# Software-pipelining rework of the prologue and tail of a five-engine macaron block kernel: early FFN-up products, regrouped layer-norm statistics, new PSUM banks for the last chunk

A Trainium2 kernel in raw Bass, reviewed for correctness before it was run.

## The reference

~~~python
import numpy as np
import jax
import jax.numpy as jnp
def _softmax(x, axis=-1):
    return jax.nn.softmax(x, axis=axis)
def _gelu(x):
    return jax.nn.gelu(x, approximate=True)
def _silu(x):
    return jax.nn.silu(x)
def _sigmoid(x):
    return jax.nn.sigmoid(x)
def _layernorm(x, axis=-1, eps=1e-05):
    m = jnp.mean(x, axis=axis, keepdims=True)
    v = jnp.var(x, axis=axis, keepdims=True)
    return (x - m) / jnp.sqrt(v + eps)
def _scatter_add(tgt, idx, src, axis=0):
    return tgt.at[idx].add(src)
def _segment_sum(src, seg, n):
    return jax.ops.segment_sum(src, seg, n)
kernel_name = 'mk_macaron_d1_jaxref_r8_6b26a0'
def setup_inputs(seed: int=0):
    np.random.seed(seed)
    _w = jnp.asarray
    def _L0_attn_setup():
        import jax, jax.numpy as jnp
        import numpy as np
        HEADS = 8
        BLOCK = 32
        key = jax.random.key(seed)
        ks = jax.random.split(key, 4)
        b, n, d, f = (4, 512, 128, 128)
        x = jax.random.normal(ks[0], (b, n, d), dtype=jnp.float32)
        w_qkv = jax.random.normal(ks[1], (3 * d, d), dtype=jnp.float32) * d ** (-0.5)
        w_out = jax.random.normal(ks[2], (d, d), dtype=jnp.float32) * d ** (-0.5)
        b_out = jnp.zeros((d,), dtype=jnp.float32)
        proj = jax.random.normal(ks[3], (HEADS, d // HEADS, f), dtype=jnp.float32) * (d // HEADS) ** (-0.5)
        return {'x': x, 'w_qkv': w_qkv, 'w_out': w_out, 'b_out': b_out, 'proj': proj}
    _L0_attn_in = _L0_attn_setup()
    def _L0_ffn_setup():
        import jax, jax.numpy as jnp
        import numpy as np
        HIDDEN = 128
        INTER = 512
        key = jax.random.key(seed)
        k1, k2, k3, k4, k5 = jax.random.split(key, 5)
        hidden_states = jax.random.normal(k1, (4, 256, HIDDEN), dtype=jnp.float32)
        W1 = jax.random.normal(k2, (HIDDEN, INTER), dtype=jnp.float32) * (1.0 / np.sqrt(HIDDEN))
        b1 = jax.random.normal(k3, (INTER,), dtype=jnp.float32) * 0.02
        W2 = jax.random.normal(k4, (INTER, HIDDEN), dtype=jnp.float32) * (1.0 / np.sqrt(INTER))
        b2 = jax.random.normal(k5, (HIDDEN,), dtype=jnp.float32) * 0.02
        return {'hidden_states': hidden_states, 'W1': W1, 'b1': b1, 'W2': W2, 'b2': b2}
    _L0_ffn_in = _L0_ffn_setup()
    _d = {'L0_attn_x': _L0_attn_in['x'], 'L0_attn_w_qkv': _L0_attn_in['w_qkv'], 'L0_attn_w_out': _L0_attn_in['w_out'], 'L0_attn_b_out': _L0_attn_in['b_out'], 'L0_attn_proj': _L0_attn_in['proj'], 'L0_ffn_W1': _L0_ffn_in['W1'], 'L0_ffn_b1': _L0_ffn_in['b1'], 'L0_ffn_W2': _L0_ffn_in['W2'], 'L0_ffn_b2': _L0_ffn_in['b2']}
    _x0 = _d['L0_attn_x']
    _d['L0_attn_x'] = jax.random.normal(jax.random.fold_in(jax.random.key(seed), 1), (4, 512, 128), dtype=_x0.dtype)
    del _x0
    return _d
def reference(L0_attn_x, L0_attn_w_qkv, L0_attn_w_out, L0_attn_b_out, L0_attn_proj, L0_ffn_W1, L0_ffn_b1, L0_ffn_W2, L0_ffn_b2):
    def _L0_attn_ref(x, w_qkv, w_out, b_out, proj):
        import jax, jax.numpy as jnp
        import numpy as np
        HEADS = 8
        BLOCK = 32
        b, n, d = x.shape
        h = HEADS
        hd = d // h
        nb = n // BLOCK
        qkv = x @ w_qkv.T
        q, k, v = jnp.split(qkv, 3, axis=-1)
        def to_blocks(t):
            return t.reshape(b, n, h, hd).transpose(0, 2, 1, 3).reshape(b, h, nb, BLOCK, hd)
        q, k, v = (to_blocks(q), to_blocks(k), to_blocks(v))
        qp = jax.nn.elu(jnp.einsum('bhcsd,hdf->bhcsf', q, proj)) + 1.0
        kp = jax.nn.elu(jnp.einsum('bhcsd,hdf->bhcsf', k, proj)) + 1.0
        kv = jnp.einsum('bhcsf,bhcsd->bhcfd', kp, v)
        num = jnp.einsum('bhcsf,bhcfd->bhcsd', qp, kv)
        ksum = kp.sum(axis=3)
        z = 1.0 / (jnp.einsum('bhcsf,bhcf->bhcs', qp, ksum) + 1e-08)
        out = num * z[..., None]
        out = out.reshape(b, h, n, hd).transpose(0, 2, 1, 3).reshape(b, n, d)
        return out @ w_out.T + b_out
    def _L0_ffn_ref(hidden_states, W1, b1, W2, b2):
        import jax, jax.numpy as jnp
        import numpy as np
        HIDDEN = 128
        INTER = 512
        h = jax.nn.relu(jnp.einsum('bsh,hi->bsi', hidden_states, W1) + b1)
        return jnp.einsum('bsi,ih->bsh', h, W2) + b2
    x = L0_attn_x
    x = x + 0.5 * _L0_ffn_ref(_layernorm(x, axis=-1), L0_ffn_W1, L0_ffn_b1, L0_ffn_W2, L0_ffn_b2)
    x = x + _L0_attn_ref(_layernorm(x, axis=-1), L0_attn_w_qkv, L0_attn_w_out, L0_attn_b_out, L0_attn_proj)
    x = x + 0.5 * _L0_ffn_ref(_layernorm(x, axis=-1), L0_ffn_W1, L0_ffn_b1, L0_ffn_W2, L0_ffn_b2)
    return x
_drawn_inputs = setup_inputs
def setup_inputs(seed=0):
    import zlib
    import numpy as np
    out = dict(_drawn_inputs(seed))
    spreads = {'L0_attn_b_out': (0.0, 0.1)}
    factors = {'L0_attn_proj': 4.806, 'L0_ffn_b1': 5.173, 'L0_ffn_b2': 3.11}
    for name, (base, spread) in spreads.items():
        noise = np.random.default_rng([zlib.crc32(name.encode()), seed]).standard_normal(out[name].shape)
        drawn = base * np.exp(spread * noise) if base else spread * noise
        out[name] = jnp.asarray(drawn.astype(out[name].dtype))
    for name, factor in factors.items():
        out[name] = (out[name] * factor).astype(out[name].dtype)
    return out
~~~

## The kernel before

This version passed the check below.

Parts that the change does not touch are left out, as marked.

~~~python
from contextlib import ExitStack
import concourse.bass as bass
from concourse import mybir
F32 = mybir.dt.float32
F32R = mybir.dt.float32r
ALU = mybir.AluOpType
ACT = mybir.ActivationFunctionType
P = 128
D = 128
INTER = 512
NI = INTER // P
HEADS = 8
HD = D // HEADS
F = 128
BLOCK = 32
CHUNK = 512
NT = CHUNK // P
NB = P // BLOCK
VW = HD + 1
ROWS = 4 * HD
HALF = HEADS // 2
GROUP = 2
NG = HEADS // GROUP
FEAT_BUFS = 3
EPS = 1e-5
Z_EPS = 1e-8
def macaron_kernel(nc, x, w_qkv, w_out, b_out, proj, W1, b1, W2, b2, out):
    B, N, _ = x.shape
    NC = B * N // CHUNK
# ... lines 30 to 32 left out
    with ExitStack() as ctx:
        def sb(name, shape, dt=F32):
            return ctx.enter_context(nc.sbuf_tensor(name, shape, dt))
        def sem(name):
            return ctx.enter_context(nc.semaphore(name))
# ... lines 38 to 91 left out
        wide = [ctx.enter_context(nc.psum_tensor(f"wide{i}", [P, 2, CHUNK], F32)) for i in range(2)]
        S = ctx.enter_context(nc.psum_tensor("S", [P, CHUNK], F32))[:, :]
        O = ctx.enter_context(nc.psum_tensor("O", [P, CHUNK], F32))[:, :]
        X = [ctx.enter_context(nc.psum_tensor(f"X{i}", [P, CHUNK], F32))[:, :] for i in range(2)]
# ... lines 96 to 118 left out
        xn_hi = [sem(f"xn_hi{k}") for k in range(3)]
        hidden_ready = [sem(f"hidden_ready{k}") for k in range(2)]
        q_hi_ready = sem("q_hi_ready")
        v_ready = sem("v_ready")
        attnT_ready = sem("attnT_ready")
        stat_part = [sem(f"stat_part{k}") for k in range(3)]
        xn_ready = [sem(f"xn_ready{k}") for k in range(3)]
        xn_lo = [sem(f"xn_lo{k}") for k in range(3)]
        feat_ready = sem("feat_ready")
        z_part = sem("z_part")
        attn_ready = sem("attn_ready")
        x1_ready = sem("x1_ready")
        x2_ready = sem("x2_ready")
        x3_ready = sem("x3_ready")
        k_hi_ready = sem("k_hi_ready")
        qk_lo_ready = sem("qk_lo_ready")
        rstd_ready = [sem(f"rstd_ready{k}") for k in range(3)]
        x_b2_ready = sem("x_b2_ready")
        x1_bout_ready = sem("x1_bout_ready")
        x2_b2_ready = sem("x2_b2_ready")
        W_W1, W_QKV, W_B1, W_W2, W_PROJ, W_OUT, W_BOUT, W_B2, W_ONES = range(9)
        def wait(eng, semaphore, count):
            if not isinstance(count, int) or count > 0:
                eng.wait_ge(semaphore, count)
        TILES = [slice(0, NT // 2), slice(NT // 2, NT)]
        TOKENS = [slice(0, CHUNK // 2), slice(CHUNK // 2, CHUNK)]
        FIRST_NORM_BANKS = [None, X[0], O, S]
        FIRST_SUM_BANKS = [O, S, wide[0][:, 0, :], wide[0][:, 1, :]]
        LAST_SUM_BANKS = [wide[0][:, 0, :], wide[0][:, 1, :], wide[1][:, 0, :], wide[1][:, 1, :]]
        block = ctx.enter_context(nc.Block())
        def schedule(eng, step):
            step(0, ahead=True, ffn_b=False)
            with eng.Fori(1, NC - 1) as c:
                step(c, ahead=True, ffn_b=True)
            step(NC - 1, ahead=False, ffn_b=True)
        @block.sync
        def _(sp):
            def move_qk(c):
                def spread_rows(source, g, first):
                    heads = slice(g * HALF, (g + 1) * HALF)
                    for r in (first, first + 2 * HD):
                        sp.dma_start(qk_packed[r:r + HD, heads, :, :].bitcast(F32),
# ... lines 161 to 169 left out
            def store(c):
                wait(sp, x3_ready, c + 1)
                sp.dma_start(out_chunks[c], x3[:, :, :]).then_inc(stored, 16)
            def step(c, ahead, ffn_b):
                if ahead:
                    move_qk(c + 1)
                if ffn_b:
                    store(c - 1)
            sp.dma_start(x_in[:, 0, :, :], x_chunks[0]).then_inc(x_first, 16)
            sp.dma_start(w1[:, :], W1).then_inc(w_loaded[W_W1], 16)
            sp.dma_start(wqkv_rows[:, :, :], w_qkv.rearrange("(s r) d -> r s d", s=3)).then_inc(w_loaded[W_QKV], 16)
# ... lines 181 to 183 left out
            for r in range(0, ROWS, HD):
                sp.dma_start(proj_rows[r:r + HD, :, :], proj.rearrange("h d f -> d h f")).then_inc(w_loaded[W_PROJ], 16)
            sp.dma_start(x_in[:, 1:, :, :].rearrange("p c t d -> p (c t) d"), x_others).then_inc(x_rest, 16)
            sp.wait_ge(consts, 2)
            sp.dma_start(qk_packed[ROWS:ROWS + 1, :, :, :].bitcast(F32), ones[:, :]).then_inc(w_loaded[W_ONES], 16)
# ... lines 189 to 193 left out
            for g in range(2):
                sp.wait_ge(x3_ready, NC + g)
                sp.dma_start(out_chunks[NC - 1][:, TILES[g], :], x3[:, TILES[g], :]).then_inc(stored, 16)
            sp.wait_ge(stored, 16 * (NC + 1))
        @block.tensor
        def _(pe):
            def turn_normed(k, c, bank, tiles=slice(0, NT)):
                first = NT * c if k == 0 else 0
                for t in range(tiles.start, tiles.stop):
                    wait(pe, xn_ready[k], NT * c + t + 1)
                    mm = pe.transpose(bank[:, t * P:(t + 1) * P], xn[k][:, first + t, :], ident[:, :])
                mm.then_inc(turned[k], 1)
            def split_product(bank, w_hi, w_lo, k, tokens=slice(0, CHUNK)):
                pe.matmul(bank, w_hi, xnT_hi[k][:, tokens], start=True, stop=False)
                pe.matmul(bank, w_lo, xnT_hi[k][:, tokens], start=False, stop=False)
                return pe.matmul(bank, w_hi, xnT_lo[k][:, tokens], start=False, stop=True)
            def ffn_up(k, c, i, bank, tokens=None):
                cols = slice(i * P, (i + 1) * P)
                if tokens is None:
                    tokens = bass.ds(c * CHUNK, CHUNK) if k == 0 else slice(0, CHUNK)
                split_product(bank, w1_hi[:, cols], w1_lo[:, cols], 2 * k, tokens).then_inc(hidden_sum[k], 1)
            def ffn_down(k, call, i, bank, tiles=slice(0, NT)):
                wait(pe, hidden_ready[k], NI * call + i + 1)
                for t in range(tiles.start, tiles.stop):
                    mm = pe.matmul(bank[:, t * D:(t + 1) * D], hidden[k][:, i, t * P:(t + 1) * P], w2[:, i, :],
                                   start=(i == 0 and t == tiles.start),
                                   stop=(i == NI - 1 and t == tiles.stop - 1))
                if i == NI - 1:
                    mm.then_inc(y_sum[k], 1)
            def qk_product(tokens=slice(0, CHUNK)):
                for s in range(2):
                    mm = split_product(wide[0][:, s, tokens], wqk_hi[:, s, :], wqk_lo[:, s, :], 1, tokens)
                    if tokens.stop == CHUNK:
                        mm.then_inc(qk_sum, 1)
            def v_product(tiles=slice(0, NT)):
                for t in range(tiles.start, tiles.stop):
                    bank, tokens = wide[1][:, 0, t * D:(t + 1) * D], slice(t * P, (t + 1) * P)
                    pe.matmul(bank, xnT_hi[1][:, tokens], wv_hi[:, :], start=True, stop=False)
                    pe.matmul(bank, xnT_hi[1][:, tokens], wv_lo[:, :], start=False, stop=False)
                    mm = pe.matmul(bank, xnT_lo[1][:, tokens], wv_hi[:, :], start=False, stop=True)
                if tiles.stop == NT:
                    mm.then_inc(v_sum, 1)
            def feature_product(c, h):
                for s in range(2):
                    mm = pe.matmul(wide[h % 2][:, s, :], proj_packed[:, h, :], qk_packed[:, h, s, :],
                                   start=True, stop=True)
                mm.then_inc(t_sum, 1)
            def first_features(c):
                wait(pe, qk_moved[0], 4 * 16 * (c + 1))
                feature_product(c, 0)
                wait(pe, v_ready, NB * (c + 1))
                feature_product(c, 1)
            def score(c, h):
                g = h // GROUP
                wait(pe, feat_ready, HEADS * c + h + 1)
                if h and h % GROUP == 0:
                    wait(pe, scores_out, NG * c + h // GROUP)
                for t in range(NT):
                    for j in range(NB):
                        tok = slice(t * P + j * BLOCK, t * P + (j + 1) * BLOCK)
                        col = ((h % GROUP) * NT + t) * BLOCK
                        mm = pe.matmul(S[j * BLOCK:(j + 1) * BLOCK, col:col + BLOCK],
# ... lines 256 to 279 left out
                                   attnT[:, t, :, :].rearrange("p j q -> p (j q)"), woutT[:, :],
                                   start=True, stop=True)
                mm.then_inc(out_sum, 1)
            def step(c, ahead, ffn_b):
                if ffn_b:
                    turn_normed(2, c - 1, O)
                if ahead:
                    wait(pe, xn_lo[0], c + 3)
                    ffn_up(0, c + 1, 0, X[0])
                    ffn_up(0, c + 1, 1, X[1])
                    wait(pe, hidden_ready[0], NI * (c + 2) + 1)
                    ffn_up(0, c + 1, 2, X[0])
                wait(pe, feat_ready, HEADS * c + 1)
                feature_product(c, 2)
                if ahead:
                    wait(pe, hidden_ready[0], NI * (c + 2) + 2)
                    ffn_up(0, c + 1, 3, X[1])
                else:
                    wait(pe, xn_lo[2], c)
                    ffn_up(1, c - 1, 0, X[0])
                    ffn_up(1, c - 1, 1, X[1])
                wait(pe, feat_ready, HEADS * c + 2)
                feature_product(c, 3)
                score(c, 0)
                score(c, 1)
                if ahead:
                    wait(pe, hidden_ready[0], NI * (c + 2) + 3)
                    ffn_down(0, c + 2, 0, X[0])
                    ffn_down(0, c + 2, 1, X[0])
                else:
                    wait(pe, hidden_ready[1], NI * (c - 1) + 1)
                    ffn_up(1, c - 1, 2, X[0])
                wait(pe, feat_ready, HEADS * c + 3)
                wait(pe, qk_moved[1], 4 * 16 * (c + 1))
                feature_product(c, 4)
                score(c, 2)
                if ahead:
                    ffn_down(0, c + 2, 2, X[0])
                    ffn_down(0, c + 2, 3, X[0])
                else:
                    wait(pe, hidden_ready[1], NI * (c - 1) + 2)
                    ffn_up(1, c - 1, 3, X[1])
                wait(pe, feat_ready, HEADS * c + 4)
                feature_product(c, 5)
                score(c, 3)
                if ffn_b:
                    wait(pe, xn_lo[2], c)
                mix(c, 0)
                if not ahead:
                    wait(pe, hidden_ready[1], NI * (c - 1) + 3)
                    ffn_down(1, c - 1, 0, X[0])
                wait(pe, feat_ready, HEADS * c + 5)
                feature_product(c, 6)
                score(c, 4)
                mix(c, 1)
                if ahead and ffn_b:
                    ffn_up(1, c - 1, 0, X[1])
                if not ahead:
                    ffn_down(1, c - 1, 1, X[0])
                wait(pe, feat_ready, HEADS * c + 6)
                feature_product(c, 7)
                score(c, 5)
                if ahead:
                    wait(pe, x1_ready, c + 3)
                    if ffn_b:
                        ffn_up(1, c - 1, 1, X[0])
                else:
                    ffn_down(1, c - 1, 2, X[0])
                    ffn_down(1, c - 1, 3, X[0])
                score(c, 6)
                if ahead:
                    if ffn_b:
                        wait(pe, hidden_ready[1], NI * (c - 1) + 1)
                    turn_normed(1, c + 1, X[1])
                    if ffn_b:
                        wait(pe, hidden_ready[1], NI * (c - 1) + 2)
                        ffn_up(1, c - 1, 2, X[0])
                score(c, 7)
                if ahead:
                    wait(pe, feat_ready, HEADS * c + 7)
                    wait(pe, xn_hi[1], c + 3)
                    wait(pe, xn_lo[1], c + 3)
                    qk_product()
                wait(pe, attn_ready, 2 * c + 1)
                mix(c, 2)
                if ahead:
                    if ffn_b:
                        ffn_up(1, c - 1, 3, X[1])
                    wait(pe, feat_ready, HEADS * c + 8)
                    v_product()
                mix(c, 3)
                if ahead and ffn_b:
                    ffn_down(1, c - 1, 0, S)
                    wait(pe, hidden_ready[1], NI * (c - 1) + 3)
                turn_attn(c, X[0] if ahead else X[1])
                if ahead and ffn_b:
                    ffn_down(1, c - 1, 1, S)
                out_product(c, O)
                if ahead:
                    first_features(c + 1)
                    if ffn_b:
                        ffn_down(1, c - 1, 2, S)
                        ffn_down(1, c - 1, 3, S)
            pe.wait_ge(consts, 1)
            pe.wait_ge(w_loaded[W_B1], 16)
            pe.transpose(S[:, 0:NI], b1_rows[:, :], ident[0:NI, 0:NI]).then_inc(w_turned, 1)
            for g in range(2):
                turn_normed(0, 0, X[g][:, :], TILES[g])
            pe.wait_ge(w_loaded[W_QKV], 16)
            for s in range(3):
# ... lines 390 to 394 left out
            for g in range(2):
                wait(pe, xn_lo[0], g + 1)
                for i in range(NI):
                    if g == 1:
                        wait(pe, hidden_ready[0], i + 1)
                    ffn_up(0, 0, i, FIRST_SUM_BANKS[i][:, TOKENS[g]], TOKENS[g])
            for g in range(2):
                for i in range(NI):
                    ffn_down(0, g, i, X[g], TILES[g])
            for g in range(2):
                turn_normed(1, 0, FIRST_SUM_BANKS[g], TILES[g])
            pe.wait_ge(w_split, 8)
            for g in range(2):
                wait(pe, xn_hi[1], g + 1)
                wait(pe, xn_lo[1], g + 1)
                qk_product(TOKENS[g])
            v_product()
            for c in range(1, NC):
                turn_normed(0, c, FIRST_NORM_BANKS[c])
            pe.wait_ge(w_split, 9)
            pe.wait_ge(w_act, 4)
            pe.wait_ge(w_loaded[W_ONES], 32)
            pe.wait_ge(consts, 7)
            first_features(0)
            schedule(pe, step)
            for g in range(2):
                turn_normed(2, NC - 1, X[g], TILES[g])
            for g in range(2):
                wait(pe, xn_lo[2], NC + g)
                for i in range(NI):
                    if g == 1:
                        wait(pe, hidden_ready[1], NI * (NC - 1) + i + 1)
                    ffn_up(1, NC - 1, i, LAST_SUM_BANKS[i][:, TOKENS[g]], TOKENS[g])
            for g in range(2):
                for i in range(NI):
                    ffn_down(1, NC - 1 + g, i, X[g], TILES[g])
        @block.scalar
        def _(act):
            def normed_hi(k, call, bank, tokens=slice(0, CHUNK)):
                wait(act, turned[k], call + 1)
                nc.scalar.copy(xnT_hi[k][:, tokens], bank).then_inc(xn_hi[k], 1)
            def relu(k, call, i, bank, tokens=slice(0, CHUNK)):
                wait(act, hidden_sum[k], NI * call + i + 1)
                nc.scalar.activation(hidden[k][:, i, tokens], bank, ACT.Relu,
                                     bias=b1_cols[:, i:i + 1]).then_inc(hidden_ready[k], 1)
            def exp(c, h):
                wait(act, t_sum, HEADS * c + h + 1)
# ... lines 442 to 454 left out
            def v_copy(c):
                wait(act, v_sum, c + 1)
                wait(act, mixed, NG * c)
                for j in range(NB):
                    rows = slice(j * BLOCK, (j + 1) * BLOCK)
                    nc.scalar.copy(v_blocks[rows, :, :, j, 0:HD].rearrange("p t h d -> p (t h) d"),
                                   wide[1][rows, 0, :].rearrange("p (th d) -> p th d", d=HD)).then_inc(v_ready, 1)
            def attn_copy(c, bank):
                wait(act, attn_turned, c + 1)
                wait(act, out_sum, c)
                nc.scalar.copy(attnT[:, :, :, :].rearrange("p t j q -> p j t q"),
                               bank.rearrange("p (j t q) -> p j t q", j=NB, t=NT)).then_inc(attnT_ready, 1)
            def step(c, ahead, ffn_b):
                if ffn_b:
                    normed_hi(2, c - 1, O)
                if ahead:
                    relu(0, c + 2, 0, X[0])
                    relu(0, c + 2, 1, X[1])
                exp(c, 2)
                if ahead:
                    relu(0, c + 2, 2, X[0])
                else:
                    relu(1, c - 1, 0, X[0])
                exp(c, 3)
                if ahead:
                    relu(0, c + 2, 3, X[1])
                else:
                    relu(1, c - 1, 1, X[1])
                scores_copy(c, 0)
                exp(c, 4)
                if not ahead:
                    relu(1, c - 1, 2, X[0])
                exp(c, 5)
                if not ahead:
                    relu(1, c - 1, 3, X[1])
                scores_copy(c, 1)
                exp(c, 6)
                if ahead and ffn_b:
                    relu(1, c - 1, 0, X[1])
                exp(c, 7)
                scores_copy(c, 2)
                if ahead:
                    if ffn_b:
                        relu(1, c - 1, 1, X[0])
                    normed_hi(1, c + 2, X[1])
                    if ffn_b:
                        relu(1, c - 1, 2, X[0])
                scores_copy(c, 3)
                if ahead:
                    q_hi_copy(c + 1)
                    if ffn_b:
                        relu(1, c - 1, 3, X[1])
                    v_copy(c + 1)
                attn_copy(c, X[0] if ahead else X[1])
                if ahead:
                    exp(c + 1, 0)
# ... lines 511 to 516 left out
            act.wait_ge(w_turned, 1)
            nc.scalar.copy(b1_cols[:, :], S[:, 0:NI]).then_inc(w_act, 1)
            for g in range(2):
                normed_hi(0, g, X[g][:, TOKENS[g]], TOKENS[g])
            act.wait_ge(w_act, 2)
            for g in range(2):
                for i in range(NI):
                    relu(0, g, i, FIRST_SUM_BANKS[i][:, TOKENS[g]], TOKENS[g])
            act.wait_ge(w_loaded[W_PROJ], 16 * 4)
            nc.scalar.copy(proj_round[:, :, :], proj_rows[:, :, :]).then_inc(w_act, 1)
            nc.scalar.copy(proj_packed[0:2 * HD, :, :], proj_rows[0:2 * HD, :, :]).then_inc(w_act, 1)
            for g in range(2):
                normed_hi(1, g, FIRST_SUM_BANKS[g][:, TOKENS[g]], TOKENS[g])
            q_hi_copy(0)
            act.wait_ge(consts, 7)
            v_copy(0)
            for c in range(1, NC):
                normed_hi(0, c + 1, FIRST_NORM_BANKS[c], slice(c * CHUNK, (c + 1) * CHUNK))
            exp(0, 0)
            exp(0, 1)
            schedule(act, step)
            for g in range(2):
                normed_hi(2, NC - 1 + g, X[g][:, TOKENS[g]], TOKENS[g])
            for g in range(2):
                for i in range(NI):
                    relu(1, NC - 1 + g, i, LAST_SUM_BANKS[i][:, TOKENS[g]], TOKENS[g])
        @block.vector
        def _(dve):
            def norm_stats(k, n, src, tiles=slice(0, NT)):
                base = 4 * n
                for t in range(tiles.stop - tiles.start):
                    bn = nc.vector.bn_stats(stats[k][:, tiles.start + t, :], src[:, t, :])
                bn.then_inc(stat_part[k], 1)
                even, odd = stats[k][:, tiles, 0:3], stats[k][:, tiles, 3:6]
                wait(dve, stat_part[k], base + 1)
                nc.vector.tensor_tensor(gap[k][:, tiles], even[:, :, 1], odd[:, :, 1], ALU.subtract)
                nc.vector.tensor_tensor(both[k][:, tiles, :], even[:, :, 1:3], odd[:, :, 1:3], ALU.add).then_inc(stat_part[k], 1)
                wait(dve, stat_part[k], base + 2)
                nc.vector.tensor_tensor(gap_sq[k][:, tiles], gap[k][:, tiles], gap[k][:, tiles], ALU.mult)
                nc.vector.tensor_scalar(mean[k][:, tiles], both[k][:, tiles, 0], 0.5, None, ALU.mult)
                nc.vector.tensor_scalar(spread[k][:, tiles], both[k][:, tiles, 1], 1.0 / D, EPS, ALU.mult, ALU.add).then_inc(stat_part[k], 1)
                wait(dve, stat_part[k], base + 3)
                nc.vector.scalar_tensor_tensor(out=var_eps[k][:, tiles], in0=gap_sq[k][:, tiles], scalar=0.25,
                                               in1=spread[k][:, tiles], op0=ALU.mult, op1=ALU.add).then_inc(stat_part[k], 1)
            def norm_apply(k, n, src, tiles=slice(0, NT)):
                wait(dve, rstd_ready[k], n + 1)
                for t in range(tiles.start, tiles.stop):
                    nc.vector.tensor_scalar(xn[k][:, t, :], src[:, t - tiles.start, :], mean[k][:, t:t + 1],
                                            rstd[k][:, t:t + 1], ALU.subtract, ALU.mult).then_inc(xn_ready[k], 1)
            def normed_lo(k, call, bank, tokens=slice(0, CHUNK)):
                wait(dve, xn_hi[k], call + 1)
                nc.vector.tensor_tensor(xnT_lo[k][:, tokens], bank, xnT_hi[k][:, tokens].bitcast(F32),
                                        ALU.subtract).then_inc(xn_lo[k], 1)
            def feature(c, h):
                wait(dve, exp_done, HEADS * c + h + 1)
                wait(dve, scored, HEADS * c + h + 1 - FEAT_BUFS if h >= FEAT_BUFS else HEADS * c)
                nc.vector.scalar_tensor_tensor(
                    out=feat[:, h % FEAT_BUFS, :, :], in0=expo[:, h % 2, :, :], scalar=1.0,
# ... lines 575 to 590 left out
            def step(c, ahead, ffn_b):
                feature(c, 1)
                if ffn_b:
                    normed_lo(2, c - 1, O)
                for h in range(2, 5):
                    feature(c, h)
# ... lines 597 to 599 left out
                if ahead:
                    norm_stats(1, c + 2, x1)
                else:
                    divide(c, 0)
                feature(c, 6)
                if ahead:
                    norm_apply(1, c + 2, x1)
                feature(c, 7)
                if ahead:
                    normed_lo(1, c + 2, X[1])
                    divide(c, 0)
                    qk_parts(c + 1)
                else:
                    ffn_b_residual(c - 1, X[0])
                divide(c, 1)
                wait(dve, out_sum, c + 1)
                wait(dve, x1_bout_ready, c + 1)
                if ffn_b:
                    wait(dve, x2_b2_ready, c)
                if ahead:
                    add_out_product(slice(0, NT))
                    wait(dve, x2_ready, c + 1)
                    norm_stats(2, c, x2)
                    feature(c + 1, 0)
                    norm_apply(2, c, x2)
                    if ffn_b:
                        ffn_b_residual(c - 1, S)
            def add_out_product(tiles):
                tokens = slice(tiles.start * P, tiles.stop * P)
                nc.vector.tensor_tensor(x2[:, tiles, :], x1_bout[:, tiles, :],
                                        O[:, tokens].rearrange("p (t d) -> p t d", d=D),
                                        ALU.add).then_inc(x2_ready, 1)
            def ffn_a_residual(c):
                wait(dve, y_sum[0], c + 2)
                wait(dve, x1_bout_ready, c)
                add_half(x1, x_b2[:, c, :, :], X[0], x1_ready)
                wait(dve, x1_ready, c + 2)
            def ffn_b_residual(c, bank):
                wait(dve, y_sum[1], c + 1)
                wait(dve, x2_b2_ready, c + 1)
                wait(dve, stored, 16 * c)
                add_half(x3, x2_b2, bank, x3_ready)
            def add_half(dst, src, bank, ready, tiles=slice(0, NT)):
                nc.vector.scalar_tensor_tensor(out=dst[:, tiles, :],
                                               in0=bank.rearrange("p (t d) -> p t d", d=D)[:, tiles, :],
                                               scalar=0.5, in1=src[:, tiles, :], op0=ALU.mult,
                                               op1=ALU.add).then_inc(ready, 1)
            def qk_parts(c):
# ... lines 648 to 650 left out
                nc.vector.tensor_copy(qk_hi[:, 1, :], wide[0][:, 1, :]).then_inc(k_hi_ready, 1)
                for s, ready in ((0, q_hi_ready), (1, k_hi_ready)):
                    wait(dve, ready, c + 1)
                    nc.vector.tensor_tensor(qk_lo[:, s, :], wide[0][:, s, :], qk_hi[:, s, :].bitcast(F32),
                                            ALU.subtract).then_inc(qk_lo_ready, 1)
            dve.wait_ge(x_first, 16)
            for g in range(2):
                norm_stats(0, g, x_in[:, 0, TILES[g], :], TILES[g])
            dve.wait_ge(w1_hi_ready, 1)
            nc.vector.tensor_tensor(w1_lo[:, :], w1[:, :], w1_hi[:, :].bitcast(F32), ALU.subtract).then_inc(w_split, 1)
            for g in range(2):
                norm_apply(0, g, x_in[:, 0, TILES[g], :], TILES[g])
            for g in range(2):
                normed_lo(0, g, X[g][:, TOKENS[g]], TOKENS[g])
            dve.wait_ge(w_turned, 2)
            turned_w = wide[1][:, 0, :].rearrange("p (s c) -> p s c", c=D)
            for s in range(2):
                nc.vector.tensor_copy(wqk_hi[:, s, :].rearrange("p (g d h) -> p g d h", g=2, h=HALF),
# ... lines 669 to 675 left out
                                        ALU.subtract).then_inc(w_split, 1)
            nc.vector.tensor_tensor(wv_lo[:, :], turned_w[:, 2, :], wv_hi[:, :].bitcast(F32),
                                    ALU.subtract).then_inc(w_split, 1)
            nc.vector.tensor_copy(woutT[:, :], turned_w[:, 3, :]).then_inc(w_split, 1)
            dve.wait_ge(x_rest, 16)
            others, x_in_others = slice(NT, NC * NT), x_in[:, 1:, :, :].rearrange("p c t d -> p (c t) d")
            norm_stats(0, 2, x_in_others, others)
            dve.wait_ge(x_b2_ready, 2)
            for g in range(2):
                dve.wait_ge(y_sum[0], g + 1)
                add_half(x1, x_b2[:, 0, :, :], X[g], x1_ready, TILES[g])
                dve.wait_ge(x1_ready, g + 1)
                norm_stats(1, g, x1[:, TILES[g], :], TILES[g])
            for g in range(2):
                norm_apply(1, g, x1[:, TILES[g], :], TILES[g])
            dve.wait_ge(w_act, 3)
            nc.vector.tensor_tensor(proj_packed[2 * HD:ROWS, :, :], proj_rows[2 * HD:ROWS, :, :],
                                    proj_round[2 * HD:ROWS, :, :].bitcast(F32), ALU.subtract).then_inc(w_split, 1)
            for g in range(2):
                normed_lo(1, g, FIRST_SUM_BANKS[g][:, TOKENS[g]], TOKENS[g])
            qk_parts(0)
            norm_apply(0, 2, x_in_others, others)
            for c in range(1, NC):
                normed_lo(0, c + 1, FIRST_NORM_BANKS[c], slice(c * CHUNK, (c + 1) * CHUNK))
            dve.wait_ge(x_b2_ready, NC + 1)
            feature(0, 0)
            schedule(dve, step)
            for g in range(2):
                add_out_product(TILES[g])
                dve.wait_ge(x2_ready, NC + g)
                norm_stats(2, NC - 1 + g, x2[:, TILES[g], :], TILES[g])
            for g in range(2):
                norm_apply(2, NC - 1 + g, x2[:, TILES[g], :], TILES[g])
            for g in range(2):
                normed_lo(2, NC - 1 + g, X[g][:, TOKENS[g]], TOKENS[g])
            dve.wait_ge(x2_b2_ready, NC)
            dve.wait_ge(stored, 16 * (NC - 1))
            for g in range(2):
                dve.wait_ge(y_sum[1], NC + g)
                add_half(x3, x2_b2, X[g], x3_ready, TILES[g])
        @block.gpsimd
        def _(pool):
            def reciprocal_root(k, n, tiles=slice(0, NT)):
                wait(pool, stat_part[k], 4 * (n + 1))
                nc.gpsimd.tensor_tensor(rstd[k][:, tiles], var_eps[k][:, tiles], minus_half[:, tiles], ALU.pow).then_inc(rstd_ready[k], 1)
            def add_bout(c):
                wait(pool, x1_ready, c + 2)
                wait(pool, x2_ready, c)
                nc.gpsimd.tensor_tensor(x1_bout[:, :, :], x1[:, :, :],
                                        bout_bc[:, :].rearrange("p (a d) -> p a d", a=1).broadcast_to([P, NT, D]),
                                        ALU.add).then_inc(x1_bout_ready, 1)
            def add_b2(c):
                nc.gpsimd.tensor_tensor(x2_b2[:, :, :], x2[:, :, :],
                                        b2_half[:, :].rearrange("p (a d) -> p a d", a=1).broadcast_to([P, NT, D]),
                                        ALU.add).then_inc(x2_b2_ready, 1)
            def step(c, ahead, ffn_b):
                if ffn_b:
                    add_b2(c - 1)
                if ahead:
                    reciprocal_root(1, c + 2)
                    reciprocal_root(2, c)
                if ahead:
                    add_bout(c + 1)
                if ffn_b:
                    wait(pool, x3_ready, c)
            nc.gpsimd.memset(minus_half[:, :], -0.5).then_inc(pool_set, 1)
            nc.gpsimd.memset(ident[:, :], 0.0).then_inc(pool_set, 1)
            pool.wait_ge(pool_set, 2)
            nc.gpsimd.affine_select(out=ident[:, :], in_=ident[:, :], compare_op=ALU.not_equal, fill=1.0,
                                    base=0, pattern=[[-1, P]], channel_multiplier=1).then_inc(consts, 1)
            nc.gpsimd.memset(ones[:, :], 1.0).then_inc(consts, 1)
            for g in range(2):
                reciprocal_root(0, g, TILES[g])
            def add_b2_to_x(c):
                nc.gpsimd.tensor_tensor(x_b2[:, c, :, :], x_in[:, c, :, :],
                                        b2_half[:, :].rearrange("p (a d) -> p a d", a=1).broadcast_to([P, NT, D]),
                                        ALU.add).then_inc(x_b2_ready, 1)
            pool.wait_ge(w_loaded[W_B2], 16)
            nc.gpsimd.tensor_scalar(b2_half[:, :], b2_bc[:, :], 0.5, None, ALU.mult).then_inc(x_b2_ready, 1)
            pool.wait_ge(x_b2_ready, 1)
            pool.wait_ge(x_first, 16)
            add_b2_to_x(0)
            nc.gpsimd.memset(v_blocks[:, :, :, :, :], 0.0).then_inc(consts, 1)
            pool.wait_ge(consts, 3)
            for j in range(NB):
                nc.gpsimd.memset(v_blocks[j * BLOCK:(j + 1) * BLOCK, :, :, j, HD:VW], 1.0).then_inc(consts, 1)
                pool.wait_ge(consts, 4 + j)
            reciprocal_root(0, 2, slice(NT, NC * NT))
            for g in range(2):
                reciprocal_root(1, g, TILES[g])
            pool.wait_ge(x_rest, 16)
            for c in range(1, NC):
                add_b2_to_x(c)
            pool.wait_ge(w_loaded[W_BOUT], 16)
            add_bout(0)
            schedule(pool, step)
            for g in range(2):
                reciprocal_root(2, NC - 1 + g, TILES[g])
            add_b2(NC - 1)
_INS = ['L0_attn_x', 'L0_attn_w_qkv', 'L0_attn_w_out', 'L0_attn_b_out', 'L0_attn_proj',
        'L0_ffn_W1', 'L0_ffn_b1', 'L0_ffn_W2', 'L0_ffn_b2']
def kernel(**inputs):
    import numpy as _np
    import concourse.bacc as _bacc
# ... lines 780 to 783 left out
    for name in _INS:
        a = _np.ascontiguousarray(inputs[name])
        arrays[f"in_{name}_dram"] = a
        args.append(nc.dram_tensor(f"in_{name}_dram", a.shape, _mybir.dt.from_np(a.dtype), kind="ExternalInput").ap())
    shape = inputs['L0_attn_x'].shape
    args.append(nc.dram_tensor("out_0_dram", shape, _mybir.dt.from_np(_np.dtype("float32")), kind="ExternalOutput").ap())
# ... lines 790 to 793 left out
~~~

## The change

The change shortens the ramp-up and drain of the chunk pipeline. The first three up-projections of chunk 1 and their ReLUs move out of step 0 into the prologue. Layer-norm work is split into `norm_parts`, `norm_join` and `norm_apply`, with the waits hoisted to the callers so that statistics and applies interleave better. In the last step, the second FFN's final down products and its residual are deferred, and the last chunk uses banks `X[1]` and `S` so that `X[0]` can stay occupied longer.

~~~diff
--- before.py
+++ after.py
@@ -141,8 +141,9 @@
             if not isinstance(count, int) or count > 0:
                 eng.wait_ge(semaphore, count)
         TILES = [slice(0, NT // 2), slice(NT // 2, NT)]
         TOKENS = [slice(0, CHUNK // 2), slice(CHUNK // 2, CHUNK)]
+        LAST_BANKS = [X[1], S]
         FIRST_NORM_BANKS = [None, X[0], O, S]
         FIRST_SUM_BANKS = [O, S, wide[0][:, 0, :], wide[0][:, 1, :]]
         LAST_SUM_BANKS = [wide[0][:, 0, :], wide[0][:, 1, :], wide[1][:, 0, :], wide[1][:, 1, :]]
         block = ctx.enter_context(nc.Block())
@@ -237,8 +238,14 @@
                 for s in range(2):
                     mm = pe.matmul(wide[h % 2][:, s, :], proj_packed[:, h, :], qk_packed[:, h, s, :],
                                    start=True, stop=True)
                 mm.then_inc(t_sum, 1)
+            def first_ups(c):
+                wait(pe, xn_lo[0], c + 2)
+                ffn_up(0, c, 0, X[0])
+                ffn_up(0, c, 1, X[1])
+                wait(pe, hidden_ready[0], NI * (c + 1) + 1)
+                ffn_up(0, c, 2, X[0])
             def first_features(c):
                 wait(pe, qk_moved[0], 4 * 16 * (c + 1))
                 feature_product(c, 0)
                 wait(pe, v_ready, NB * (c + 1))
@@ -282,14 +289,10 @@
                 mm.then_inc(out_sum, 1)
             def step(c, ahead, ffn_b):
                 if ffn_b:
                     turn_normed(2, c - 1, O)
-                if ahead:
-                    wait(pe, xn_lo[0], c + 3)
-                    ffn_up(0, c + 1, 0, X[0])
-                    ffn_up(0, c + 1, 1, X[1])
-                    wait(pe, hidden_ready[0], NI * (c + 2) + 1)
-                    ffn_up(0, c + 1, 2, X[0])
+                if ahead and ffn_b:
+                    first_ups(c + 1)
                 wait(pe, feat_ready, HEADS * c + 1)
                 feature_product(c, 2)
                 if ahead:
                     wait(pe, hidden_ready[0], NI * (c + 2) + 2)
@@ -342,11 +345,8 @@
                 if ahead:
                     wait(pe, x1_ready, c + 3)
                     if ffn_b:
                         ffn_up(1, c - 1, 1, X[0])
-                else:
-                    ffn_down(1, c - 1, 2, X[0])
-                    ffn_down(1, c - 1, 3, X[0])
                 score(c, 6)
                 if ahead:
                     if ffn_b:
                         wait(pe, hidden_ready[1], NI * (c - 1) + 1)
@@ -379,8 +379,11 @@
                     first_features(c + 1)
                     if ffn_b:
                         ffn_down(1, c - 1, 2, S)
                         ffn_down(1, c - 1, 3, S)
+                else:
+                    ffn_down(1, c - 1, 2, X[0])
+                    ffn_down(1, c - 1, 3, X[0])
             pe.wait_ge(consts, 1)
             pe.wait_ge(w_loaded[W_B1], 16)
             pe.transpose(S[:, 0:NI], b1_rows[:, :], ident[0:NI, 0:NI]).then_inc(w_turned, 1)
             for g in range(2):
@@ -410,25 +413,26 @@
                 qk_product(TOKENS[g])
             v_product()
             for c in range(1, NC):
                 turn_normed(0, c, FIRST_NORM_BANKS[c])
+            first_ups(1)
             pe.wait_ge(w_split, 9)
             pe.wait_ge(w_act, 4)
             pe.wait_ge(w_loaded[W_ONES], 32)
             pe.wait_ge(consts, 7)
             first_features(0)
             schedule(pe, step)
             for g in range(2):
-                turn_normed(2, NC - 1, X[g], TILES[g])
+                turn_normed(2, NC - 1, LAST_BANKS[g], TILES[g])
             for g in range(2):
                 wait(pe, xn_lo[2], NC + g)
                 for i in range(NI):
                     if g == 1:
                         wait(pe, hidden_ready[1], NI * (NC - 1) + i + 1)
                     ffn_up(1, NC - 1, i, LAST_SUM_BANKS[i][:, TOKENS[g]], TOKENS[g])
             for g in range(2):
                 for i in range(NI):
-                    ffn_down(1, NC - 1 + g, i, X[g], TILES[g])
+                    ffn_down(1, NC - 1 + g, i, LAST_BANKS[g], TILES[g])
         @block.scalar
         def _(act):
             def normed_hi(k, call, bank, tokens=slice(0, CHUNK)):
                 wait(act, turned[k], call + 1)
@@ -466,13 +470,13 @@
                                bank.rearrange("p (j t q) -> p j t q", j=NB, t=NT)).then_inc(attnT_ready, 1)
             def step(c, ahead, ffn_b):
                 if ffn_b:
                     normed_hi(2, c - 1, O)
-                if ahead:
+                if ahead and ffn_b:
                     relu(0, c + 2, 0, X[0])
                     relu(0, c + 2, 1, X[1])
                 exp(c, 2)
-                if ahead:
+                if ahead and ffn_b:
                     relu(0, c + 2, 2, X[0])
                 else:
                     relu(1, c - 1, 0, X[0])
                 exp(c, 3)
@@ -531,23 +535,29 @@
             act.wait_ge(consts, 7)
             v_copy(0)
             for c in range(1, NC):
                 normed_hi(0, c + 1, FIRST_NORM_BANKS[c], slice(c * CHUNK, (c + 1) * CHUNK))
+            for i in range(3):
+                relu(0, 2, i, X[i % 2])
             exp(0, 0)
             exp(0, 1)
             schedule(act, step)
             for g in range(2):
-                normed_hi(2, NC - 1 + g, X[g][:, TOKENS[g]], TOKENS[g])
+                normed_hi(2, NC - 1 + g, LAST_BANKS[g][:, TOKENS[g]], TOKENS[g])
             for g in range(2):
                 for i in range(NI):
                     relu(1, NC - 1 + g, i, LAST_SUM_BANKS[i][:, TOKENS[g]], TOKENS[g])
         @block.vector
         def _(dve):
             def norm_stats(k, n, src, tiles=slice(0, NT)):
-                base = 4 * n
+                norm_parts(k, src, tiles)
+                norm_join(k, n, tiles)
+            def norm_parts(k, src, tiles):
                 for t in range(tiles.stop - tiles.start):
                     bn = nc.vector.bn_stats(stats[k][:, tiles.start + t, :], src[:, t, :])
                 bn.then_inc(stat_part[k], 1)
+            def norm_join(k, n, tiles):
+                base = 4 * n
                 even, odd = stats[k][:, tiles, 0:3], stats[k][:, tiles, 3:6]
                 wait(dve, stat_part[k], base + 1)
                 nc.vector.tensor_tensor(gap[k][:, tiles], even[:, :, 1], odd[:, :, 1], ALU.subtract)
                 nc.vector.tensor_tensor(both[k][:, tiles, :], even[:, :, 1:3], odd[:, :, 1:3], ALU.add).then_inc(stat_part[k], 1)
@@ -557,10 +567,9 @@
                 nc.vector.tensor_scalar(spread[k][:, tiles], both[k][:, tiles, 1], 1.0 / D, EPS, ALU.mult, ALU.add).then_inc(stat_part[k], 1)
                 wait(dve, stat_part[k], base + 3)
                 nc.vector.scalar_tensor_tensor(out=var_eps[k][:, tiles], in0=gap_sq[k][:, tiles], scalar=0.25,
                                                in1=spread[k][:, tiles], op0=ALU.mult, op1=ALU.add).then_inc(stat_part[k], 1)
-            def norm_apply(k, n, src, tiles=slice(0, NT)):
-                wait(dve, rstd_ready[k], n + 1)
+            def norm_apply(k, src, tiles=slice(0, NT)):
                 for t in range(tiles.start, tiles.stop):
                     nc.vector.tensor_scalar(xn[k][:, t, :], src[:, t - tiles.start, :], mean[k][:, t:t + 1],
                                             rstd[k][:, t:t + 1], ALU.subtract, ALU.mult).then_inc(xn_ready[k], 1)
             def normed_lo(k, call, bank, tokens=slice(0, CHUNK)):
@@ -602,16 +611,15 @@
                 else:
                     divide(c, 0)
                 feature(c, 6)
                 if ahead:
-                    norm_apply(1, c + 2, x1)
+                    wait(dve, rstd_ready[1], c + 3)
+                    norm_apply(1, x1)
                 feature(c, 7)
                 if ahead:
                     normed_lo(1, c + 2, X[1])
                     divide(c, 0)
                     qk_parts(c + 1)
-                else:
-                    ffn_b_residual(c - 1, X[0])
                 divide(c, 1)
                 wait(dve, out_sum, c + 1)
                 wait(dve, x1_bout_ready, c + 1)
                 if ffn_b:
@@ -620,9 +628,10 @@
                     add_out_product(slice(0, NT))
                     wait(dve, x2_ready, c + 1)
                     norm_stats(2, c, x2)
                     feature(c + 1, 0)
-                    norm_apply(2, c, x2)
+                    wait(dve, rstd_ready[2], c + 1)
+                    norm_apply(2, x2)
                     if ffn_b:
                         ffn_b_residual(c - 1, S)
             def add_out_product(tiles):
                 tokens = slice(tiles.start * P, tiles.stop * P)
@@ -653,14 +662,14 @@
                     wait(dve, ready, c + 1)
                     nc.vector.tensor_tensor(qk_lo[:, s, :], wide[0][:, s, :], qk_hi[:, s, :].bitcast(F32),
                                             ALU.subtract).then_inc(qk_lo_ready, 1)
             dve.wait_ge(x_first, 16)
-            for g in range(2):
-                norm_stats(0, g, x_in[:, 0, TILES[g], :], TILES[g])
+            norm_stats(0, 0, x_in[:, 0, :, :])
             dve.wait_ge(w1_hi_ready, 1)
             nc.vector.tensor_tensor(w1_lo[:, :], w1[:, :], w1_hi[:, :].bitcast(F32), ALU.subtract).then_inc(w_split, 1)
             for g in range(2):
-                norm_apply(0, g, x_in[:, 0, TILES[g], :], TILES[g])
+                dve.wait_ge(rstd_ready[0], g + 1)
+                norm_apply(0, x_in[:, 0, TILES[g], :], TILES[g])
             for g in range(2):
                 normed_lo(0, g, X[g][:, TOKENS[g]], TOKENS[g])
             dve.wait_ge(w_turned, 2)
             turned_w = wide[1][:, 0, :].rearrange("p (s c) -> p s c", c=D)
@@ -678,46 +687,52 @@
                                     ALU.subtract).then_inc(w_split, 1)
             nc.vector.tensor_copy(woutT[:, :], turned_w[:, 3, :]).then_inc(w_split, 1)
             dve.wait_ge(x_rest, 16)
             others, x_in_others = slice(NT, NC * NT), x_in[:, 1:, :, :].rearrange("p c t d -> p (c t) d")
-            norm_stats(0, 2, x_in_others, others)
+            norm_stats(0, 1, x_in_others, others)
             dve.wait_ge(x_b2_ready, 2)
             for g in range(2):
                 dve.wait_ge(y_sum[0], g + 1)
                 add_half(x1, x_b2[:, 0, :, :], X[g], x1_ready, TILES[g])
                 dve.wait_ge(x1_ready, g + 1)
-                norm_stats(1, g, x1[:, TILES[g], :], TILES[g])
-            for g in range(2):
-                norm_apply(1, g, x1[:, TILES[g], :], TILES[g])
+                norm_parts(1, x1[:, TILES[g], :], TILES[g])
+                if g == 1:
+                    dve.wait_ge(rstd_ready[1], 1)
+                    norm_apply(1, x1[:, TILES[0], :], TILES[0])
+                norm_join(1, g, TILES[g])
+            dve.wait_ge(rstd_ready[1], 2)
+            norm_apply(1, x1[:, TILES[1], :], TILES[1])
+            for g in range(2):
+                normed_lo(1, g, FIRST_SUM_BANKS[g][:, TOKENS[g]], TOKENS[g])
             dve.wait_ge(w_act, 3)
             nc.vector.tensor_tensor(proj_packed[2 * HD:ROWS, :, :], proj_rows[2 * HD:ROWS, :, :],
                                     proj_round[2 * HD:ROWS, :, :].bitcast(F32), ALU.subtract).then_inc(w_split, 1)
-            for g in range(2):
-                normed_lo(1, g, FIRST_SUM_BANKS[g][:, TOKENS[g]], TOKENS[g])
+            dve.wait_ge(rstd_ready[0], 3)
+            norm_apply(0, x_in[:, 1, :, :], slice(NT, 2 * NT))
             qk_parts(0)
-            norm_apply(0, 2, x_in_others, others)
+            norm_apply(0, x_in[:, 2:, :, :].rearrange("p c t d -> p (c t) d"), slice(2 * NT, NC * NT))
             for c in range(1, NC):
                 normed_lo(0, c + 1, FIRST_NORM_BANKS[c], slice(c * CHUNK, (c + 1) * CHUNK))
             dve.wait_ge(x_b2_ready, NC + 1)
             feature(0, 0)
             schedule(dve, step)
-            for g in range(2):
-                add_out_product(TILES[g])
-                dve.wait_ge(x2_ready, NC + g)
-                norm_stats(2, NC - 1 + g, x2[:, TILES[g], :], TILES[g])
-            for g in range(2):
-                norm_apply(2, NC - 1 + g, x2[:, TILES[g], :], TILES[g])
-            for g in range(2):
-                normed_lo(2, NC - 1 + g, X[g][:, TOKENS[g]], TOKENS[g])
+            add_out_product(slice(0, NT))
+            dve.wait_ge(x2_ready, NC)
+            norm_stats(2, NC - 1, x2)
+            for g in range(2):
+                dve.wait_ge(rstd_ready[2], NC + g)
+                norm_apply(2, x2[:, TILES[g], :], TILES[g])
+            for g in range(2):
+                normed_lo(2, NC - 1 + g, LAST_BANKS[g][:, TOKENS[g]], TOKENS[g])
+            ffn_b_residual(NC - 2, X[0])
             dve.wait_ge(x2_b2_ready, NC)
             dve.wait_ge(stored, 16 * (NC - 1))
             for g in range(2):
                 dve.wait_ge(y_sum[1], NC + g)
-                add_half(x3, x2_b2, X[g], x3_ready, TILES[g])
+                add_half(x3, x2_b2, LAST_BANKS[g], x3_ready, TILES[g])
         @block.gpsimd
         def _(pool):
-            def reciprocal_root(k, n, tiles=slice(0, NT)):
-                wait(pool, stat_part[k], 4 * (n + 1))
+            def reciprocal_root(k, tiles=slice(0, NT)):
                 nc.gpsimd.tensor_tensor(rstd[k][:, tiles], var_eps[k][:, tiles], minus_half[:, tiles], ALU.pow).then_inc(rstd_ready[k], 1)
             def add_bout(c):
                 wait(pool, x1_ready, c + 2)
                 wait(pool, x2_ready, c)
@@ -731,22 +746,25 @@
             def step(c, ahead, ffn_b):
                 if ffn_b:
                     add_b2(c - 1)
                 if ahead:
-                    reciprocal_root(1, c + 2)
-                    reciprocal_root(2, c)
+                    wait(pool, stat_part[1], 4 * (c + 3))
+                    reciprocal_root(1)
+                    wait(pool, stat_part[2], 4 * (c + 1))
+                    reciprocal_root(2)
                 if ahead:
                     add_bout(c + 1)
-                if ffn_b:
+                if ahead and ffn_b:
                     wait(pool, x3_ready, c)
             nc.gpsimd.memset(minus_half[:, :], -0.5).then_inc(pool_set, 1)
             nc.gpsimd.memset(ident[:, :], 0.0).then_inc(pool_set, 1)
             pool.wait_ge(pool_set, 2)
             nc.gpsimd.affine_select(out=ident[:, :], in_=ident[:, :], compare_op=ALU.not_equal, fill=1.0,
                                     base=0, pattern=[[-1, P]], channel_multiplier=1).then_inc(consts, 1)
             nc.gpsimd.memset(ones[:, :], 1.0).then_inc(consts, 1)
-            for g in range(2):
-                reciprocal_root(0, g, TILES[g])
+            pool.wait_ge(stat_part[0], 4)
+            for g in range(2):
+                reciprocal_root(0, TILES[g])
             def add_b2_to_x(c):
                 nc.gpsimd.tensor_tensor(x_b2[:, c, :, :], x_in[:, c, :, :],
                                         b2_half[:, :].rearrange("p (a d) -> p a d", a=1).broadcast_to([P, NT, D]),
                                         ALU.add).then_inc(x_b2_ready, 1)
@@ -759,19 +777,23 @@
             pool.wait_ge(consts, 3)
             for j in range(NB):
                 nc.gpsimd.memset(v_blocks[j * BLOCK:(j + 1) * BLOCK, :, :, j, HD:VW], 1.0).then_inc(consts, 1)
                 pool.wait_ge(consts, 4 + j)
-            reciprocal_root(0, 2, slice(NT, NC * NT))
-            for g in range(2):
-                reciprocal_root(1, g, TILES[g])
+            for g in range(2):
+                pool.wait_ge(stat_part[1], 4 * (g + 1))
+                reciprocal_root(1, TILES[g])
+            pool.wait_ge(stat_part[0], 8)
+            reciprocal_root(0, slice(NT, NC * NT))
             pool.wait_ge(x_rest, 16)
             for c in range(1, NC):
                 add_b2_to_x(c)
             pool.wait_ge(w_loaded[W_BOUT], 16)
             add_bout(0)
             schedule(pool, step)
-            for g in range(2):
-                reciprocal_root(2, NC - 1 + g, TILES[g])
+            pool.wait_ge(stat_part[2], 4 * NC)
+            for g in range(2):
+                reciprocal_root(2, TILES[g])
+            pool.wait_ge(x3_ready, NC - 1)
             add_b2(NC - 1)
 _INS = ['L0_attn_x', 'L0_attn_w_qkv', 'L0_attn_w_out', 'L0_attn_b_out', 'L0_attn_proj',
         'L0_ffn_W1', 'L0_ffn_b1', 'L0_ffn_W2', 'L0_ffn_b2']
 def kernel(**inputs):
~~~

## The check

The check is the build for the chip, then a run in the instruction-level simulator with its race detector on. The run must end, and the outputs must be finite and agree with the reference within bounds. The ways it can end:

A. it passes
B. a data race: two accesses to the same memory (SBUF, PSUM or DRAM) that nothing orders, a PSUM bank conflict among them
C. a semaphore race: a wait that different increments can meet, or an increment or clear that is not ordered with a wait and can change what the wait sees
D. deadlock or hang: instructions wait on each other for ever, whether the build finds the cycle, the simulator stops, or the run times out
E. NaN or inf turns up in an output or on the way
F. wrong values: finite, but they differ from the reference by more than the check allows
G. a read of memory that was never written or still holds another tile's data, or an access out of bounds
H. the build refuses the kernel: no space, an operand or instruction that the hardware rules do not allow, or a check of the builder such as low-precision accumulation
I. the chip stops the program with an error

## The review, before the run

With the given shapes NC = 4, NT = NI = NB = 4 and HEADS = 8. `schedule` runs step 0 as (ahead, not ffn_b), steps 1 and 2 with both flags, and step 3 as (not ahead, ffn_b).

**Least trusted place: the scalar engine's `step`.** The second guard became `if ahead and ffn_b: relu(0, c + 2, 2, X[0])`, but its `else: relu(1, c - 1, 0, X[0])` stayed. That `else` used to mean "last step". It is now also taken in step 0, where ahead is True and ffn_b is False.

- Step 0 therefore emits `relu(1, -1, 0, X[0])`. Its wait count is NI·(−1)+0+1 = −3, and the `wait` helper drops counts that are not positive.
- The activation is issued unguarded. It reads `X[0]`, writes `hidden[1][:, 0, :]` and increments `hidden_ready[1]`.
- PE has no matching `ffn_up(1, -1, ...)`.

**Is that read of `X[0]` ordered?**
- It is ordered after the previous write, because ACT already waited `hidden_sum[0]` ≥ 11 for `relu(0, 2, 2, X[0])` in the prologue.
- The next writer is PE's `ffn_down(0, c + 2, 0, X[0])` in step 0, behind `wait(pe, hidden_ready[0], NI * (c + 2) + 3)` = 11. The prologue ReLU supplies that 11th increment, before `exp(0, 0)`.
- PE's other waits by then are `feat_ready` ≥ 2, which reach back only to `exp(0, 1)`.
- The stray ReLU sits after `exp(0, 2)`, so nothing orders it before the matmul write. PE writes a bank that ACT may still be reading; the Trainium skill's PSUM page counts that overlap on one bank and quadrant as a collision.
- In the old code the ReLU at this place was the very one that count 11 covered.

**The extra count also persists.** `hidden_ready[1]` runs one ahead in every later step.
- Step 1: `wait(pe, hidden_ready[1], NI * (c - 1) + 1)` = 1 is already met. `turn_normed(1, c + 1, X[1])` is no longer held until `relu(1, 0, 0, X[1])` has read the bank.
- The wait for 2 before `ffn_up(1, c - 1, 2, X[0])` is met one ReLU early.
- `ffn_down(1, ..., 3, ...)` waits for 4 and can read `hidden[1][:, 3, :]` while it is being written.
- Step 3: the wait for 9 before `ffn_up(1, 2, 2, X[0])` is met by eight real increments plus the stray one.

These are further unordered pairs, and they could corrupt values as well. All increments of `hidden_ready[1]` come from ACT in program order, so this is not two producers meeting one wait. The count is too high, so no wait starves.

**Checked and found safe:**
- `first_ups(1)`: `xn_lo[0]` ≥ 3 follows both reads of `X[0]` (turned chunk 1) and, through DVE order, `add_half` on `X[1]`. `hidden_ready[0]` ≥ 9 is the ReLU of product 0. Step 0's `ffn_up(0, 1, 3, X[1])` waits for 10, the ReLU of product 1.
- `stat_part[0]`: 4, then 8; Pool waits for 4 and 8. `rstd_ready[0]` reaches 3, and DVE waits for 1, 2 and 3.
- `stat_part[1]`: `norm_parts` for g = 1 makes 5, `norm_join(1, 1)` waits from base 4, and Pool waits for 4 and 8. DVE's wait on `rstd_ready[1]` ≥ 1 needs only the fourth increment, so there is no cycle.
- Split `norm_apply(0, ...)`: tiles 4–7, then 8–15, with source index `t - tiles.start`; `xn_ready[0]` still reaches 16 in order.
- `w_split`: eight increments precede the moved ninth, matching PE's waits.
- Tail counts: `stat_part[2]` 16, `rstd_ready[2]` 4 and 5, `x2_ready` 4, `x3_ready` 3 then 5.
- `LAST_BANKS`: `X[1]` is free once `attn_copy` has led to `out_sum` and `xn_ready[2]`; `S` is free after the last `scores_copy`.
- Deferred `ffn_b_residual(NC - 2, X[0])`: Pool takes its roots before waiting on `x3_ready` ≥ 3, so there is no cycle. `add_b2(3)` overwrites `x2_b2` only after that wait.
- Shapes, dtypes and numerics are unchanged. The stray ReLU reads written data, so no NaN is expected.

Chances: A 2%, B 89%, C 3%, D 2%, E 0.5%, F 2.5%, G 0.5%, H 0.3%, I 0.2%.
Forecast: B.

## The result

The version failed with a data race.

~~~text
PsumBankConflict: PSUM bank conflict (core 0): PE WRITE(X0) and the earlier Activation READ(X0) both use PSUM bank 6, partitions 0-31, and nothing orders them: the earlier instruction is Activation instruction #33 and engine PE is only synchronized with Activation instructions through #31. Two engines may not access one 2048-byte PSUM bank within the same 32-partition quadrant at the same time, reads included and whether or not their bytes overlap (here partitions 0-127 on Activation and 0-127 on PE): the bank is one single-ported RAM per partition and the hardware does not arbitrate. On trn2 the NEFF runs to completion and NRT reports TRAINIUM_NC_ERROR_TYPE_PSUM_COLLISION (NRT_EXEC_COMPLETED_WITH_ERR, code 1004), a colliding read can return corrupted data and a colliding Activation or DVE write is mostly dropped; measured for every pairing of a PE write, an Activation read or write and a DVE read or write in one block, clean across quadrants and across banks. Order the two with a semaphore wait, or put them on different banks. (neuron-cc's scheduler fences such pairs, in a pass concourse does not run; Tile serializes the accesses to each PSUM bank.)
Prior Instruction I-1343 : ACT Activation out=[dt.float32@hidden1_set:[[2048, 128], [1, 512]]] in=[dt.float32@X0_set:[[512, 128], [1, 512]], dt.float32@b1_cols_set:[[4, 128], [1, 1]], 1, 0] func=ActivationFunctionType.Relu  update:S[hidden_ready1]++1
Current Instruction I-333 :  PE Matmult wait:S[hidden_ready0]>=9 out=[dt.float32@X0_set:[[512, 128], [1, 128]]] in=[dt.float32@w2_set:[[512, 128], [1, 128]], dt.float32@hidden0_set:[[2048, 128], [1, 128]]] start_tensor_calc=True stop_tensor_calc=False tile_size=(128, 128) tile_position=(0, 0) 
~~~

## The repair

A later version passed the same check. Against the failing version:

~~~diff
--- before.py
+++ after.py
@@ -471,19 +471,19 @@
             def step(c, ahead, ffn_b):
                 if ffn_b:
                     normed_hi(2, c - 1, O)
                 if ahead and ffn_b:
                     relu(0, c + 2, 0, X[0])
                     relu(0, c + 2, 1, X[1])
                 exp(c, 2)
                 if ahead and ffn_b:
                     relu(0, c + 2, 2, X[0])
-                else:
+                if not ahead:
                     relu(1, c - 1, 0, X[0])
                 exp(c, 3)
                 if ahead:
                     relu(0, c + 2, 3, X[1])
                 else:
                     relu(1, c - 1, 1, X[1])
                 scores_copy(c, 0)
                 exp(c, 4)
                 if not ahead:
~~~

## Why

**The cause.** The first three ReLUs of chunk 1 moved from step 0 into the scalar prologue (`relu(0, 2, i, X[i % 2])`). The guards in the scalar `step` were narrowed to match. The second guard became `if ahead and ffn_b: relu(0, c + 2, 2, X[0])` but kept its `else: relu(1, c - 1, 0, X[0])`.

Before the change, that `else` meant only the last step. Now it also covers step 0, which `schedule` calls with `ahead=True, ffn_b=False`.

**What step 0 then emits.** Scalar issues `relu(1, -1, 0, X[0])`. Its wait is for `hidden_sum[1]` at NI·(−1)+0+1 = −3, and the helper `wait` drops non-positive counts. The printed Activation indeed carries no wait. It reads X0, writes hidden1 and increments `hidden_ready1`, as the message shows. No other ReLU into `hidden[1]` precedes the conflicting write.

**The other side.** The printed PE matmul has w2 and hidden0 as operands, starts a sum in X0 and waits for `hidden_ready0` ≥ 9. In `ffn_down`, NI·call+i+1 = 9 gives call 2, i 0, which is `ffn_down(0, c + 2, 0, X[0])` with c = 0.

**Why nothing orders the two.**
- The explicit wait just before that call is for 11, and the prologue's third moved ReLU already supplies the 11th increment.
- PE's latest link to scalar work by then is `feat_ready` ≥ 2. It runs through `feature(0, 1)` back to `exp(0, 1)`.
- Scalar then runs `exp(0, 2)` and the extra ReLU. The tool's #31 and #33 fit this order if each `exp` is one instruction; the rest of its body is among the lines left out.

In the version before, the ReLU at this place was the 11th increment itself, so the same wait covered it.

**The repair.** It replaces that one `else:` with `if not ahead:`. Step 0 then issues no ReLU there, steps 1 and 2 still take the first branch, and step 3 still issues `relu(1, c - 1, 0, X[0])`.

This is a cure. The extra instruction had no matching product, and without it `hidden_ready[1]` counts only real ReLUs again. No other line changed, and that version passed. So the early `first_ups`, the split statistics, `LAST_BANKS` and the late residual needed no repair to pass this check.

**What is not settled.** The failing run reports only this first conflict. By the code, the surplus increment would leave later waits on `hidden_ready[1]` one ReLU short. One example is the wait for 2 before `ffn_up(1, c - 1, 2, X[0])` in step 1, which `relu(1, 0, 0, X[1])` would already meet while `relu(1, 0, 1, X[0])` may still be reading. Whether such pairs would be reported, or would change the output, was not run.

## On a chip

Harm is possible: the Trainium skill's PSUM page says a TensorE write that meets a ScalarE read in one bank and quadrant raises an error status and that the read mostly returns wrong data, and the tool message names the same status and says that a colliding read can return corrupted data. Whether these two instructions would overlap in time on a chip is not shown. The data of this particular ReLU looks unused, by the code, but its surplus increment also loosens later waits.

## The review in hindsight

The review named the line, the trip, the bank and the right letter. The deciding step was asking which steps now reach the `else`. It worked out the wait count of −3, then compared PE's wait for 11 with the place where the 11th increment is now made.

One follow-on claim is wrong: "`ffn_down(1, ..., 3, ...)` waits for 4 and can read `hidden[1][:, 3, :]` while it is being written". The count 4 belongs to step 1. There PE runs `first_features(c + 1)` before that product, which waits for `v_ready` at NB·(c+2). Scalar issues `v_copy(c + 1)` only after `relu(1, c - 1, 3, X[1])`, so the write is already ordered. The loosened wait was judged without looking for another path.

The claim about `turn_normed(1, c + 1, X[1])` has the same gap. `score(c, 6)` waits for `scores_out` first, and the call `scores_copy(c, 2)` follows that ReLU in scalar order. The increment itself is in lines left out. Neither claim affects the forecast.

## What to carry to other kernels

When a guard on an `if` is narrowed, list every flag combination that now falls into its `else`, and check that each was meant to run there. A wait helper that skips non-positive counts lets an out-of-range call issue with no wait at all, so evaluate the count for the first trip. When a producer moves earlier, the old wait count is met earlier too, so check that every remaining reader of the bank is still covered by some wait.
